# A change to a kernel

A Trainium2 kernel in Tile for eight cores. Each change is traced through the code before it is run; then its result is given, and at the end why.

## The inputs

From the reference program:

~~~python
kernel_name = 'mk_recurrent_d1_jaxref_r2_9564ea'
_drawn_inputs = setup_float32
def setup_float32(seed: int=0):
    np.random.seed(seed)
    _w = jnp.asarray
    def _L0_attn_setup():
        import jax, jax.numpy as jnp
        import numpy as np
        D_MODEL = 1024
        N_HEADS = 16
        HEAD_DIM = D_MODEL // N_HEADS
        SCALE = HEAD_DIM ** (-0.5)
        key = jax.random.key(0)
        ks = jax.random.split(key, 9)
        B, L, D = (4, 2048, D_MODEL)
        s = 1.0 / np.sqrt(D)
        inp = {'x': jax.random.normal(ks[0], (B, L, D), dtype=jnp.float32)}
        inp['Wq'] = jax.random.normal(ks[1], (D, D), dtype=jnp.float32) * s
        inp['bq'] = jnp.zeros((D,), dtype=jnp.float32)
        inp['Wk'] = jax.random.normal(ks[2], (D, D), dtype=jnp.float32) * s
        inp['bk'] = jnp.zeros((D,), dtype=jnp.float32)
        inp['Wv'] = jax.random.normal(ks[3], (D, D), dtype=jnp.float32) * s
        inp['bv'] = jnp.zeros((D,), dtype=jnp.float32)
        inp['Wo'] = jax.random.normal(ks[4], (D, D), dtype=jnp.float32) * s
        inp['bo'] = jnp.zeros((D,), dtype=jnp.float32)
        return inp
    _L0_attn_in = _L0_attn_setup()
    def _L0_ffn_setup():
        import jax, jax.numpy as jnp
        import numpy as np
        E = 8
        K = 2
        CAP = 256
        H = 1024
        F = 4096
        key = jax.random.key(0)
        ks = jax.random.split(key, 6)
        inp = {'hidden_states': jax.random.normal(ks[0], (2, 512, H), jnp.float32), 'router_w': jax.random.normal(ks[1], (E, H), jnp.float32) * (0.01 / np.sqrt(H)), 'w1': jax.random.normal(ks[2], (F, H), jnp.float32) * (1.0 / np.sqrt(H)), 'b1': jax.random.normal(ks[3], (F,), jnp.float32) * 0.01, 'w2': jax.random.normal(ks[4], (H, F), jnp.float32) * (1.0 / np.sqrt(F)), 'b2': jax.random.normal(ks[5], (H,), jnp.float32) * 0.01}
        return inp
    _L0_ffn_in = _L0_ffn_setup()
    _d = {'L0_attn_x': _L0_attn_in['x'], 'L0_attn_Wq': _L0_attn_in['Wq'], 'L0_attn_bq': _L0_attn_in['bq'], 'L0_attn_Wk': _L0_attn_in['Wk'], 'L0_attn_bk': _L0_attn_in['bk'], 'L0_attn_Wv': _L0_attn_in['Wv'], 'L0_attn_bv': _L0_attn_in['bv'], 'L0_attn_Wo': _L0_attn_in['Wo'], 'L0_attn_bo': _L0_attn_in['bo'], 'L0_ffn_router_w': _L0_ffn_in['router_w'], 'L0_ffn_w1': _L0_ffn_in['w1'], 'L0_ffn_b1': _L0_ffn_in['b1'], 'L0_ffn_w2': _L0_ffn_in['w2'], 'L0_ffn_b2': _L0_ffn_in['b2']}
    _x0 = _d['L0_attn_x']
    _d['L0_attn_x'] = jax.random.normal(jax.random.fold_in(jax.random.key(0), 1), (4, 1024, 1024), dtype=_x0.dtype)
    del _x0
    return _d
def setup_float32(seed=0):
    import zlib
    import numpy as np
    out = dict(_drawn_inputs(seed))
    spreads = {'L0_attn_bq': (0.0, 0.432),
     'L0_attn_bk': (0.0, 0.333),
     'L0_attn_bv': (0.0, 0.1),
     'L0_attn_bo': (0.0, 2.0)}
    factors = {'L0_ffn_b1': 8.0, 'L0_ffn_b2': 8.0}
    for name, (base, spread) in spreads.items():
        noise = np.random.default_rng([zlib.crc32(name.encode()), seed]).standard_normal(out[name].shape)
        drawn = base * np.exp(spread * noise) if base else spread * noise
        out[name] = jnp.asarray(drawn.astype(out[name].dtype))
    for name, factor in factors.items():
        out[name] = (out[name] * factor).astype(out[name].dtype)
    return out
def setup_inputs():
    return {k: jnp.asarray(v).astype(jnp.bfloat16) for k, v in setup_float32(0).items()}
~~~

## The kernel

This version passes the check below.

~~~python
import contextlib
import concourse.bass as bass
from concourse import mybir
from concourse.masks import make_identity, make_upper_triangular
ACT = mybir.ActivationFunctionType
ALU = mybir.AluOpType
AX = mybir.AxisListType
BF = mybir.dt.bfloat16
F32 = mybir.dt.float32
U32 = mybir.dt.uint32
I32 = mybir.dt.int32
ALL8 = ("core_a", "core_b", "hbm")
GROUPS = [list(range(8))]
NB = 4
D = 1024
CAP = 256.0
NT = 32
NQ = 4
NG = 2
H = 512
def input_shard_spec():
    return {
        "L0_attn_Wq": (ALL8, None),
        "L0_attn_Wk": (ALL8, None),
        "L0_attn_Wv": (ALL8, None),
        "L0_attn_Wo": ("hbm", None),
        "L0_attn_bq": (ALL8,),
        "L0_attn_bk": (ALL8,),
        "L0_attn_bv": (ALL8,),
        "L0_attn_bo": ("hbm",),
        "L0_ffn_w1": (ALL8, None),
        "L0_ffn_b1": (ALL8,),
        "L0_ffn_w2": (None, ALL8),
        "L0_ffn_b2": ("hbm",),
    }
def kernel(tc, ins, outs):
    nc = tc.nc
    out = outs[0]
    x = ins["L0_attn_x"]
    xrows = x[:, :, :].rearrange("b l d -> (b l) d")
    xhalf = x[:, :, :].rearrange("b l (h d) -> (b l h) d", h=2)
    orows = out[:, :, :].rearrange("b l d -> (b l) d")
    pid_s = nc.sync.partition_id()
    pid_v = nc.vector.partition_id()
    kvd = nc.dram_tensor("kvd", [NB * D, 128], BF)
    TT = nc.vector.tensor_tensor
    TS = nc.vector.tensor_scalar
    STT = nc.vector.scalar_tensor_tensor
    COPY = nc.vector.tensor_copy
    MM = nc.tensor.matmul
    def after(inst, dep):
        tc.add_manual_dep(inst.ins, dep.ins.name, mybir.DependencyInfo(
            mybir.DependencyClass.Sync, mybir.DependencyReason.DATA), reason="pace")
        return inst
    with (
        tc.sbuf_pool(name="const", bufs=1) as cp,
        tc.sbuf_pool(name="big", bufs=1) as bp,
        tc.sbuf_pool(name="work", bufs=2) as wp,
        tc.psum_pool(name="ps", bufs=2) as pp,
        contextlib.ExitStack() as early,
        contextlib.ExitStack() as late,
        tc.manual_schedule(engines={mybir.EngineType.PE}),
    ):
        ep = early.enter_context(tc.sbuf_pool(name="early", bufs=1))
        rwn = ep.tile([8, D], BF, name="rwn")
        nc.scalar.dma_start(out=rwn[:], in_=ins["L0_ffn_router_w"][:, :])
        wnat = {n: ep.tile([128, D], BF, name="n_" + n) for n in ("Wk", "Wv", "Wq")}
        nc.scalar.dma_start(out=wnat["Wk"][:], in_=ins["L0_attn_Wk"][:, :])
        xs = ep.tile([128, NB, D], BF, name="xs")
        for b in range(NB):
            nc.sync.dma_start(out=xs[:, b, :], in_=x[b, bass.ds(pid_s * 128, 128), :])
        nc.sync.dma_start(out=wnat["Wv"][:], in_=ins["L0_attn_Wv"][:, :])
        bias_b = cp.tile([128, 7], BF, name="bias_b")
        for i, n in enumerate(("bq", "bk", "bv")):
            nc.sync.dma_start(out=bias_b[:, i:i + 1], in_=ins["L0_attn_" + n][:].rearrange("(p o) -> p o", o=1))
        nc.sync.dma_start(
            out=bias_b[:, 3:7], in_=ins["L0_ffn_b1"][:].rearrange("(t p) -> p t", p=128),
            allow_slow_non_contiguous=True)
        w1n = ep.tile([128, 4, D], BF, name="w1n")
        w2n = ep.tile([128, 8, 512], BF, name="w2n")
        won = ep.tile([128, 4, D], BF, name="won")
        bob = cp.tile([128, H], BF, name="bob")
        b2b = cp.tile([128, H], BF, name="b2b")
        ident = cp.tile([128, 128], BF, name="ident")
        make_identity(nc, ident[:])
        ones = cp.tile([128, 128], BF, name="ones")
        nc.vector.memset(ones[:], 1.0)
        triu = cp.tile([128, 128], BF, name="triu")
        make_upper_triangular(nc, triu[:])
        trim = cp.tile([128, 128], BF, name="trim")
        nc.gpsimd.tensor_tensor(out=trim[:], in0=triu[:], in1=ones[:], op=ALU.subtract)
        iota = cp.tile([128, 128], BF, name="iota")
        nc.gpsimd.iota(iota[:], [[1, 128]], base=0, channel_multiplier=0, allow_small_or_imprecise_dtypes=True)
        iota8 = cp.tile([128, 8], F32, name="iota8")
        nc.gpsimd.iota(iota8[:], [[1, 8]], base=0, channel_multiplier=0, allow_small_or_imprecise_dtypes=True)
        iotp = cp.tile([128, 1], F32, name="iotp")
        nc.gpsimd.iota(iotp[:], [[0, 1]], base=0, channel_multiplier=1, allow_small_or_imprecise_dtypes=True)
        iott = cp.tile([128, NT], F32, name="iott")
        nc.gpsimd.iota(iott[:], [[1, NT]], base=0, channel_multiplier=0, allow_small_or_imprecise_dtypes=True)
        iotL = cp.tile([128, 4, 16], BF, name="iotL")
        nc.gpsimd.iota(iotL[:], [[0, 4], [1, 16]], base=1, channel_multiplier=0, allow_small_or_imprecise_dtypes=True)
        iotc = cp.tile([128, 4, 2], F32, name="iotc")
        nc.gpsimd.iota(iotc[:], [[0, 4], [1, 2]], base=0, channel_multiplier=0, allow_small_or_imprecise_dtypes=True)
        mhalf = cp.tile([128, 1], F32, name="mhalf")
        nc.vector.memset(mhalf[:], -0.5)
        onesf = cp.tile([128, H], BF, name="onesf")
        nc.vector.memset(onesf[:], 1.0)
        segm = ep.tile([128, 16, NT], BF, name="segm")
        nc.gpsimd.memset(segm[:], 1.0)
        nc.gpsimd.memset(segm[:, :, 0:1], 0.0)
        def blocks(ap, n=8):
            return [ap[:, k * 128:(k + 1) * 128] for k in range(n)]
        def transpose8(dst, srcs, eng):
            ps = pp.tile([128, 8, 128], BF, name="tps", bufs=2)
            for j, s in enumerate(srcs):
                nc.tensor.transpose(ps[:, j, :], s, ident[:])
            if eng == "A":
                return nc.scalar.copy(dst, ps[:, 0:len(srcs), :])
            return COPY(out=dst, in_=ps[:, 0:len(srcs), :])
        def ln_stats(xt, stat, rstd):
            st6 = wp.tile([128, 2, 6], F32, name="st6")
            for h in range(2):
                nc.vector.bn_stats(out=st6[:, h, :], in_=xt[:, h * 512:(h + 1) * 512])
            nc.vector.bn_aggr(out=stat, in_=st6[:])
            TS(out=rstd, in0=stat[:, 1:2], scalar1=1e-5, scalar2=None, op0=ALU.add)
            nc.gpsimd.tensor_tensor(out=rstd, in0=rstd, in1=mhalf[:], op=ALU.pow)
        def ln_apply(xt, stat, rstd):
            xn = wp.tile([128, D], BF, name="xn")
            TS(out=xn[:], in0=xt, scalar1=stat[:, 0:1], scalar2=rstd, op0=ALU.subtract, op1=ALU.mult)
            return xn
        def exchange(dst, src, stream, **kw):
            with tc.collective(replica_groups=GROUPS, shared_outs=[dst], shared_ins=[],
                               sems=1, stream=stream) as cc:
                (recv,) = cc.sems
                inc = cc.remote_dma_broadcast_einops(dst, src, remote_sem=recv, **kw)
                return cc.wait_inc(recv, inc, acquire=[dst], acquire_for_writing=[])
        stat = ep.tile([128, NB, 2], F32, name="stat")
        rstd = ep.tile([128, NB], F32, name="rstd")
        lps = pp.tile([128, NB + 1, 8], F32, name="sm", bufs=1)
        rT = {}
        xnb = {}
        xT = {}
        def raw_T(b, eng):
            rT[b] = ep.tile([128, 8, 128], BF, name="rT", bufs=2)
            transpose8(rT[b][:], blocks(xs[:, b, :]), eng)
        def logits(b):
            for k in range(8):
                MM(lps[:, b, :], lhsT=rT[b][:, k, :], rhs=rwT[:, k, :], start=(k == 0), stop=(k == 7))
        def normalize(b):
            xnb[b] = ln_apply(xs[:, b, :], stat[:, b, :], rstd[:, b:b + 1])
        def send_x(b, eng):
            xo = wp.tile([128, 8, 128], BF, name="xo", bufs=2)
            ev = transpose8(xo[:], blocks(xnb[b]), eng)
            xT[b] = bp.tile([128, 8, 8, 128], BF, name=f"xT{b}", tag="xT", bufs=4)
            exchange(xT[b][:], xo[:], "x", repeat="R p k t -> S p R k t")
            return ev
        ln_stats(xs[:, 0, :], stat[:, 0, :], rstd[:, 0:1])
        normalize(0)
        rwT = ep.tile([128, 8, 8], BF, name="rwT")
        rps = pp.tile([128, 8, 8], BF, name="tps", bufs=2)
        for k in range(8):
            nc.tensor.transpose(rps[:, k, :], rwn[:, k * 128:(k + 1) * 128], ident[:8, :8])
        nc.scalar.copy(rwT[:], rps[:])
        raw_T(0, "A")
        for k in range(8):
            MM(lps[:, NB, :], lhsT=ones[:], rhs=rwT[:, k, :], start=(k == 0), stop=(k == 7))
        send_x(0, "V")
        ln_stats(xs[:, 1, :], stat[:, 1, :], rstd[:, 1:2])
        raw_T(1, "A")
        logits(0)
        ln_stats(xs[:, 2, :], stat[:, 2, :], rstd[:, 2:3])
        raw_T(2, "A")
        logits(1)
        ln_stats(xs[:, 3, :], stat[:, 3, :], rstd[:, 3:4])
        raw_T(3, "A")
        logits(2)
        logits(3)
        lraw = ep.tile([128, NB + 1, 8], F32, name="lraw")
        COPY(out=lraw[:], in_=lps[:])
        lg = ep.tile([128, NB, 8], F32, name="lg")
        top = ep.tile([128, NB, 8], F32, name="top")
        idx = ep.tile([128, NB, 8], U32, name="idx")
        pay = ep.tile([128, NB, 4], F32, name="pay")
        ex4 = ep.tile([128, NB, 8], F32, name="ex4")
        se = ep.tile([128, NB], F32, name="se")
        TT(out=lg[:], in0=lraw[:, NB:NB + 1, :].to_broadcast([128, NB, 8]),
           in1=stat[:, :, 0:1].to_broadcast([128, NB, 8]), op=ALU.mult)
        TT(out=lg[:], in0=lraw[:, 0:NB, :], in1=lg[:], op=ALU.subtract)
        TT(out=lg[:], in0=lg[:], in1=rstd[:].unsqueeze(2).to_broadcast([128, NB, 8]), op=ALU.mult)
        for b in range(NB):
            nc.vector.max(out=top[:, b, :], in_=lg[:, b, :])
        TT(out=ex4[:], in0=top[:], in1=top[:, :, 0:1].to_broadcast([128, NB, 8]), op=ALU.subtract)
        nc.scalar.activation(ex4[:], ex4[:], ACT.Exp)
        for b in range(NB):
            nc.vector.max_index(out=idx[:, b, :], in_max=top[:, b, :], in_values=lg[:, b, :])
        COPY(out=pay[:, :, 0:2], in_=idx[:, :, 0:2])
        nc.vector.tensor_reduce(out=se[:], in_=ex4[:], axis=AX.X, op=ALU.add)
        nc.vector.reciprocal(out=se[:], in_=se[:])
        TT(out=pay[:, :, 2:4], in0=ex4[:, :, 0:2], in1=se[:].unsqueeze(2).to_broadcast([128, NB, 2]), op=ALU.mult)
        pall = ep.tile([128, 8, NB, 4], F32, name="pall")
        exchange(pall[:], pay[:], "r", repeat="R p b v -> S p R b v")
        wT = {}
        def make_wT(n, eng):
            wT[n] = cp.tile([128, 8, 128], BF, name="T_" + n)
            return transpose8(wT[n][:], blocks(wnat[n]), eng)
        make_wT("Wk", "A")
        make_wT("Wv", "A")
        bias = cp.tile([128, 7], F32, name="bias")
        COPY(out=bias[:], in_=bias_b[:])
        normalize(1)
        send_x(1, "V")
        carry = cp.tile([128, NB], F32, name="carry")
        phk = {}
        kvs = {}
        def proj(w, xt, half):
            ps = pp.tile([128, 512], F32, name="mm", bufs=3)
            for k in range(8):
                MM(ps[:], lhsT=wT[w][:, k, :], rhs=xt[:, half * 4:half * 4 + 4, k, :],
                   start=(k == 0), stop=(k == 7))
            return ps
        def phi(ps, col):
            ex = wp.tile([128, 512], BF, name="phe")
            nc.scalar.activation(ex[:], ps[:], ACT.Exp, bias=bias[:, col:col + 1])
            re = wp.tile([128, 512], BF, name="phr")
            act = nc.scalar.activation(re[:], ps[:], ACT.Relu, bias=bias[:, col:col + 1])
            ph = wp.tile([128, 512], BF, name="ph")
            STT(out=ph[:], in0=ex[:], scalar=1.0, in1=re[:], op0=ALU.min, op1=ALU.add)
            return ph, act
        def k_half(b, half):
            phk[b, half], act = phi(proj("Wk", xT[b], half), 1)
            return act
        def v_half(b, half):
            psv = proj("Wv", xT[b], half)
            kv = wp.tile([128, H], F32, name="kv")
            STT(out=kv[:], in0=psv[:], scalar=bias[:, 2:3], in1=phk[b, half][:], op0=ALU.add, op1=ALU.mult,
                accum_out=carry[:, b:b + 1] if half == 0 else None)
            kvs[b, half] = wp.tile([128, H], BF, name="kvs")
            return nc.vector.tensor_tensor_scan(
                out=kvs[b, half][:], data0=onesf[:], data1=kv[:],
                initial=(0.0 if half == 0 else carry[:, b:b + 1]), op0=ALU.mult, op1=ALU.add)
        def kv_store(b, half):
            ps = pp.tile([128, 4, 128], BF, name="kps", bufs=1)
            for j in range(4):
                nc.tensor.transpose(ps[:, j, :], kvs[b, half][:, j * 128:(j + 1) * 128], ident[:])
            kvt = wp.tile([128, 4, 128], BF, name="kvt")
            nc.scalar.copy(kvt[:], ps[:])
            r0 = b * D + half * H
            nc.sync.dma_start(out=kvd[r0:r0 + H, :].rearrange("(j p) c -> p j c", p=128), in_=kvt[:])
        a00 = k_half(0, 0)
        for ft in range(4):
            after(nc.sync.dma_start(out=w1n[:, ft, :], in_=ins["L0_ffn_w1"][ft * 128:(ft + 1) * 128, :]), a00)
        after(nc.sync.dma_start(out=wnat["Wq"][:], in_=ins["L0_attn_Wq"][:, :]), a00)
        pe = ep.tile([128, 4, NT], F32, name="pe")
        COPY(out=pe[:].rearrange("p v (b r) -> p v b r", r=8), in_=pall[:].rearrange("p r b v -> p v b r"))
        oh = ep.tile([128, 16, NT], BF, name="oh")
        for j in range(2):
            TT(out=oh[:, j * 8:(j + 1) * 8, :], in0=iota8[:].unsqueeze(2).to_broadcast([128, 8, NT]),
               in1=pe[:, j, :].unsqueeze(1).to_broadcast([128, 8, NT]), op=ALU.is_equal)
        run = ep.tile([128, 16, NT], BF, name="run")
        nc.vector.tensor_tensor_scan(
            out=run[:].rearrange("p a t -> p (a t)"), data0=segm[:].rearrange("p a t -> p (a t)"),
            data1=oh[:].rearrange("p a t -> p (a t)"), initial=0.0, op0=ALU.mult, op1=ALU.add)
        v_half(0, 0)
        pos = pp.tile([128, 16, NT], F32, name="sm", bufs=1)
        MM(pos[:], lhsT=trim[:], rhs=oh[:], start=True, stop=False)
        MM(pos[:], lhsT=ones[:], rhs=run[:], start=False, stop=False)
        MM(pos[:, 8:16, :], lhsT=ones[:], rhs=run[:, 0:8, NT - 1:NT].to_broadcast([128, 8, NT]),
           start=False, stop=True)
        kp = ep.tile([128, 16, NT], BF, name="kp")
        STT(out=kp[:], in0=pos[:], scalar=CAP, in1=oh[:], op0=ALU.is_le, op1=ALU.mult)
        kj = ep.tile([128, 2, NT], F32, name="kj")
        nc.vector.tensor_reduce(
            out=kj[:], in_=kp[:].rearrange("p (j e) t -> p j t e", j=2), axis=AX.X, op=ALU.add)
        kept = ep.tile([128, NT], BF, name="kept")
        TT(out=kept[:], in0=kj[:, 0, :], in1=kj[:, 1, :], op=ALU.max)
        krun = ep.tile([128, NT], BF, name="krun")
        nc.vector.tensor_tensor_scan(
            out=krun[:], data0=onesf[:, :NT], data1=kept[:], initial=0.0, op0=ALU.mult, op1=ALU.add)
        k_half(0, 1)
        kv_store(0, 0)
        pk = pp.tile([128, 2, NT], F32, name="sm", bufs=1)
        MM(pk[:, 0, :], lhsT=trim[:], rhs=kept[:], start=True, stop=False)
        MM(pk[:, 0, :], lhsT=ones[:], rhs=krun[:], start=False, stop=True)
        MM(pk[:, 1, :], lhsT=ones[:], rhs=kept[:], start=True, stop=True)
        si = ep.tile([128, 3, NT], I32, name="si")
        STT(out=si[:, 0, :], in0=pk[:, 0, :], scalar=127.0, in1=kept[:], op0=ALU.add, op1=ALU.mult)
        TS(out=si[:, 1, :], in0=si[:, 0, :], scalar1=127, scalar2=None, op0=ALU.bitwise_and)
        TS(out=si[:, 2, :], in0=si[:, 0, :], scalar1=7, scalar2=None, op0=ALU.arith_shift_right)
        def mine(ap):
            return ap.rearrange("p (b r) -> p b r", r=8)[:, :, bass.ds(pid_v, 1)]
        hif = ep.tile([128, NB, 1], F32, name="hif")
        COPY(out=hif[:], in_=mine(si[:, 1, :]))
        lof = ep.tile([128, NB, 1], F32, name="lof")
        COPY(out=lof[:], in_=mine(si[:, 2, :]))
        til = ep.tile([128, NB, 1], F32, name="til")
        TS(out=til[:], in0=mine(iott[:]), scalar1=1.0, scalar2=None, op0=ALU.add)
        pj = ep.tile([128, 2, NT], F32, name="pj")
        TT(out=pj[:], in0=kj[:], in1=pe[:, 2:4, :], op=ALU.mult)
        ptok = ep.tile([128, NB, 1], F32, name="ptok")
        TT(out=ptok[:], in0=mine(pj[:, 0, :]), in1=mine(pj[:, 1, :]), op=ALU.add)
        rhsB = ep.tile([128, NB, 3, 16], BF, name="rhsB")
        ohl = ep.tile([128, NB, 16], BF, name="ohl")
        TT(out=ohl[:], in0=iotL[:], in1=lof[:].to_broadcast([128, NB, 16]), op=ALU.is_equal)
        TS(out=rhsB[:, :, 0, :], in0=ohl[:], scalar1=iotp[:, 0:1], scalar2=None, op0=ALU.mult)
        TT(out=rhsB[:, :, 1, :], in0=ohl[:], in1=til[:].to_broadcast([128, NB, 16]), op=ALU.mult)
        TT(out=rhsB[:, :, 2, :], in0=ohl[:], in1=ptok[:].to_broadcast([128, NB, 16]), op=ALU.mult)
        ohh = ep.tile([128, NB, 128], BF, name="ohh")
        for b in range(NB):
            TS(out=ohh[:, b, :], in0=iota[:], scalar1=hif[:, b, 0:1], scalar2=None, op0=ALU.is_equal)
        v_half(0, 1)
        pl = pp.tile([128, 48], F32, name="sm", bufs=1)
        for b in range(NB):
            MM(pl[:], lhsT=ohh[:, b, :], rhs=rhsB[:, b, :, :], start=(b == 0), stop=(b == NB - 1))
        slo = ep.tile([128, 48], BF, name="slo")
        COPY(out=slo[:], in_=pl[:])
        sla = ep.tile([128, 8, 48], BF, name="sla")
        exchange(sla[:], slo[:], "r", repeat="R p v -> S p R v")
        k_half(1, 0)
        kv_store(0, 1)
        sl = ep.tile([128, 3, 16], F32, name="sl")
        nc.vector.tensor_reduce(out=sl[:].rearrange("p v s -> p (v s)"),
                                in_=sla[:].rearrange("p r v -> p v r"), axis=AX.X, op=ALU.add)
        tokf = ep.tile([128, 16], F32, name="tokf")
        STT(out=tokf[:], in0=sl[:, 1, :], scalar=128.0, in1=sl[:, 0, :], op0=ALU.mult, op1=ALU.add)
        tokc = ep.tile([128, 16], F32, name="tokc")
        TS(out=tokc[:], in0=tokf[:], scalar1=-128.0, scalar2=0.0, op0=ALU.add, op1=ALU.max)
        own = ep.tile([128, NG, 1], U32, name="own")
        COPY(out=own[:], in_=tokc[:].rearrange("p (g r) -> p g r", g=NG)[:, :, bass.ds(pid_v, 1)])
        xg = [ep.tile([128, D], BF, name=f"xg{g}") for g in range(NG)]
        gat = []
        for g in range(NG):
            gat.append(nc.gpsimd.indirect_dma_start(
                out=xg[g][:], out_offset=None, in_=xrows,
                in_offset=bass.IndirectOffsetOnAxis(ap=own[:, g, :], axis=0)))
        ix2 = ep.tile([128, 16, 2], F32, name="ix2")
        STT(out=ix2[:], in0=tokc[:].unsqueeze(2).to_broadcast([128, 16, 2]), scalar=2.0,
            in1=iotc[:, 0:1, :].to_broadcast([128, 16, 2]), op0=ALU.mult, op1=ALU.add)
        own2 = cp.tile([128, NQ, 1], U32, name="own2")
        COPY(out=own2[:], in_=ix2[:].rearrange("p (q j) c -> p q (j c)", q=NQ)[:, :, bass.ds(pid_v, 1)])
        hp2 = ep.tile([128, 16, 2], F32, name="hp2")
        TS(out=hp2[:], in0=sl[:, 2, :].unsqueeze(2).to_broadcast([128, 16, 2]),
           scalar1=0.5, scalar2=None, op0=ALU.mult)
        hp = cp.tile([128, NQ, 1], F32, name="hp")
        COPY(out=hp[:], in_=hp2[:].rearrange("p (q j) c -> p q (j c)", q=NQ)[:, :, bass.ds(pid_v, 1)])
        tok = cp.tile([128, 16], U32, name="tok")
        COPY(out=tok[:], in_=tokc[:])
        toks = cp.tile([128, 16], U32, name="toks")
        tk2 = ep.tile([128, 16], F32, name="tk2")
        TS(out=tk2[:], in0=sl[:, 1, :], scalar1=0.5, scalar2=32768.0, op0=ALU.is_lt, op1=ALU.mult)
        STT(out=toks[:], in0=tokf[:], scalar=-128.0, in1=tk2[:], op0=ALU.add, op1=ALU.add)
        fl = ep.tile([128, 2, NT], F32, name="fl")
        STT(out=fl[:, 0, :], in0=pk[:, 1, :], scalar=0.0, in1=iott[:], op0=ALU.is_gt, op1=ALU.mult)
        TS(out=fl[:, 1, :], in0=pk[:, 1, :], scalar1=128.0, scalar2=64.0, op0=ALU.is_ge, op1=ALU.mult)
        TT(out=fl[:, 1, :], in0=fl[:, 1, :], in1=iott[:], op=ALU.add)
        flm = ep.tile([128, 2], F32, name="flm")
        nc.vector.tensor_reduce(out=flm[:, 0:1], in_=fl[:, 0, :], axis=AX.X, op=ALU.max)
        nc.vector.tensor_reduce(out=flm[:, 1:2], in_=fl[:, 1, :], axis=AX.X, op=ALU.min)
        fli = cp.tile([128, 2], I32, name="fli")
        COPY(out=fli[:], in_=flm[:])
        normalize(2)
        send_x(2, "V")
        v_half(1, 0)
        k_half(1, 1)
        kv_store(1, 0)
        gstat = cp.tile([128, NG, 2], F32, name="gstat")
        grstd = cp.tile([128, NG], F32, name="grstd")
        gT = []
        def send_g(g):
            ln_stats(xg[g][:], gstat[:, g, :], grstd[:, g:g + 1])
            xn = ln_apply(xg[g][:], gstat[:, g, :], grstd[:, g:g + 1])
            xo = wp.tile([128, 8, 128], BF, name="xo", bufs=2)
            ev = transpose8(xo[:], blocks(xn), "V")
            gT.append(bp.tile([128, 8, 8, 128], BF, name=f"gT{g}", tag="xT", bufs=4))
            exchange(gT[g][:], xo[:], "x", repeat="R p k t -> S p R k t")
            return ev
        v_half(1, 1)
        send_g(0)
        kv_store(1, 1)
        make_wT("Wq", "A")
        k_half(2, 0)
        w1T = cp.tile([128, 4, 8, 128], BF, name="w1T")
        ev = send_g(1)
        after(nc.sync.dma_start(out=w2n[:], in_=ins["L0_ffn_w2"][:, :].rearrange("(t p) f -> p t f", p=128)), ev)
        v_half(2, 0)
        for ft in range(4):
            ev = transpose8(w1T[:, ft, :, :], blocks(w1n[:, ft, :]), "AV"[ft % 2])
        after(nc.sync.dma_start(out=won[:], in_=ins["L0_attn_Wo"][:, :].rearrange("(t p) d -> p t d", p=128)), ev)
        after(nc.sync.dma_start(out=bob[:], in_=ins["L0_attn_bo"][:].partition_broadcast(128)), ev)
        after(nc.sync.dma_start(out=b2b[:], in_=ins["L0_ffn_b2"][:].partition_broadcast(128)), ev)
        normalize(3)
        send_x(3, "V")
        kv_store(2, 0)
        last = nc.values_load(fli[0:1, 0:1], min_val=0, max_val=NT - 1,
                              skip_runtime_bounds_check_because="a tile index from a max over 0..31")
        def kv_half(b, half):
            k_half(b, half)
            v_half(b, half)
            kv_store(b, half)
        with tc.If(last >= 20):
            kv_half(2, 1)
            with tc.If(last >= 24):
                kv_half(3, 0)
                with tc.If(last >= 28):
                    kv_half(3, 1)
        first = nc.sync.value_load(fli[0:1, 1:2], min_val=0, max_val=127)
        copies = iter(range(NT))
        def copy_tile(dep):
            t = next(copies, None)
            if t is not None:
                after(nc.sync.dma_start(
                    out=orows[t * 128:(t + 1) * 128, :], in_=xrows[t * 128:(t + 1) * 128, :], cond=(first <= t)), dep)
        w2T = cp.tile([128, 4, D], BF, name="w2T")
        for hh in range(4):
            ps = pp.tile([128, 4, 2, 128], BF, name="tps", bufs=2)
            for ft in range(4):
                for j in range(2):
                    nc.tensor.transpose(ps[:, ft, j, :], w2n[:, 2 * hh + j, ft * 128:(ft + 1) * 128], ident[:])
            o = w2T[:, :, hh * 256:(hh + 1) * 256]
            if hh % 2:
                COPY(out=o, in_=ps[:].rearrange("p f j h -> p f (j h)"))
            else:
                nc.scalar.copy(o, ps[:].rearrange("p f j h -> p f (j h)"))
        woT = cp.tile([128, 8, H], BF, name="woT")
        for et in range(4):
            transpose8(woT[:, :, et * 128:(et + 1) * 128], blocks(won[:, et, :]), "AV"[et % 2])
        early.close()
        lp = late.enter_context(tc.sbuf_pool(name="late", bufs=1, reuse_waits="tile"))
        xf = [lp.tile([128, H], BF, name=f"xf{q}") for q in range(NQ)]
        kvg, pq, ctr, hT, s2 = {}, {}, {}, {}, {}
        def gather_kv(g):
            kvg[g] = lp.tile([128, 8, 128], BF, name="kvg", bufs=2)
            for r in range(8):
                nc.gpsimd.indirect_dma_start(
                    out=kvg[g][:, r, :], out_offset=None, in_=kvd[:, :],
                    in_offset=bass.IndirectOffsetOnAxis(ap=tok[:, g * 8 + r:g * 8 + r + 1], axis=0))
        def gather_x(q):
            nc.gpsimd.indirect_dma_start(
                out=xf[q][:], out_offset=None, in_=xhalf,
                in_offset=bass.IndirectOffsetOnAxis(ap=own2[:, q, :], axis=0))
        def q_proj(g):
            pq[g] = [phi(proj("Wq", gT[g], half), 0)[0] for half in range(2)]
        def context(g):
            kps = pp.tile([128, 8, 128], BF, name="tps", bufs=2)
            for r in range(8):
                nc.tensor.transpose(kps[:, r, :], kvg[g][:, r, :], ident[:])
            ctx = lp.tile([128, 4, 2, 2, 128], BF, name="ctx")
            for half in range(2):
                STT(out=ctx[:, :, 0, half, :], in0=kps[:, half * 4:half * 4 + 4, :], scalar=0.125,
                    in1=pq[g][half][:].rearrange("p (r t) -> p r t", t=128), op0=ALU.mult, op1=ALU.mult)
            nc.gpsimd.tensor_copy(out=ctx[:, :, 1, :, :], in_=ctx[:, :, 0, :, :])
            ctr[g] = lp.tile([128, 8, 2, 128], BF, name="ctr", bufs=2)
            exchange(ctr[g][:], ctx[:].rearrange("p j c h t -> p (j c) h t"), "c",
                     rearrange="R p S h t -> S p R h t")
        def ffn1(q):
            hT[q] = lp.tile([128, 4, H], BF, name="hT", bufs=2)
            for ft in range(4):
                ps = pp.tile([128, 512], F32, name="mm", bufs=3)
                for k in range(8):
                    MM(ps[:], lhsT=w1T[:, ft, k, :], rhs=gT[q // 2][:, (q % 2) * 4:(q % 2) * 4 + 4, k, :],
                       start=(k == 0), stop=(k == 7))
                act = nc.scalar.activation(hT[q][:, ft, :], ps[:], ACT.Gelu, bias=bias[:, 3 + ft:4 + ft])
                copy_tile(act)
        def ffn2(q):
            yt = lp.tile([128, 4, 2, H], BF, name="yt", bufs=2)
            for j in range(4):
                for c in range(2):
                    ps = pp.tile([128, 512], F32, name="mm", bufs=3)
                    for ft in range(4):
                        MM(ps[:], lhsT=hT[q][:, ft, j * 128:(j + 1) * 128], rhs=w2T[:, ft, c * H:c * H + H],
                           start=(ft == 0), stop=(ft == 3))
                    if c:
                        ev = COPY(out=yt[:, j, c, :], in_=ps[:])
                    else:
                        ev = nc.scalar.copy(yt[:, j, c, :], ps[:])
                    copy_tile(ev)
            yr = lp.tile([128, 8, H], BF, name="yr", bufs=2)
            exchange(yr[:], yt[:].rearrange("p j c e -> p (j c) e"), "y", rearrange="R p S e -> S p R e")
            return yr
        def out_proj(q):
            sps = pp.tile([128, H], F32, name="sps", bufs=1)
            for r in range(8):
                MM(sps[:], lhsT=ctr[q // 2][:, r, q % 2, :], rhs=woT[:, r, :], start=(r == 0), stop=(r == 7))
            s2[q] = lp.tile([128, H], F32, name="s2", bufs=2)
            TT(out=s2[q][:], in0=sps[:], in1=bob[:], op=ALU.add)
        def finish(q, yr):
            TT(out=yr[:, 0:4, :], in0=yr[:, 0:4, :], in1=yr[:, 4:8, :], op=ALU.add)
            TT(out=yr[:, 0:2, :], in0=yr[:, 0:2, :], in1=yr[:, 2:4, :], op=ALU.add)
            f = lp.tile([128, H], F32, name="f")
            TT(out=f[:], in0=yr[:, 0, :], in1=yr[:, 1, :], op=ALU.add)
            TT(out=f[:], in0=f[:], in1=b2b[:], op=ALU.add)
            th = lp.tile([128, H], F32, name="th")
            nc.scalar.activation(th[:], f[:], ACT.Tanh, scale=hp[:, q, 0:1])
            STT(out=f[:], in0=th[:], scalar=1.0, in1=f[:], op0=ALU.add, op1=ALU.mult)
            STT(out=f[:], in0=f[:], scalar=hp[:, q, 0:1], in1=s2[q][:], op0=ALU.mult, op1=ALU.mult)
            res = lp.tile([128, H], BF, name="res", bufs=2)
            TT(out=res[:], in0=f[:], in1=xf[q][:], op=ALU.add)
            og = lp.tile([128, 8, H], BF, name="og", bufs=2)
            exchange(og[:], res[:], "o", repeat="R p e -> S p R e")
            return og
        def scatter(q, og):
            for j in range(4):
                sc = nc.gpsimd.indirect_dma_start(
                    out=orows, out_offset=bass.IndirectOffsetOnAxis(
                        ap=toks[:, q * 4 + j:q * 4 + j + 1], axis=0),
                    in_=og[:, 2 * j:2 * j + 2, :].rearrange("p c e -> p (c e)"), in_offset=None,
                    bounds_check=NB * D - 1, oob_is_err=False)
                tc.declare_no_dep(sc.ins, group="scatter", reason="distinct rows")
                tc.add_to_no_dep_group("scatter", sc.ins)
        q_proj(0)
        gather_kv(0)
        ffn1(0)
        context(0)
        gather_x(0)
        gather_x(1)
        y0 = ffn2(0)
        q_proj(1)
        gather_kv(1)
        ffn1(1)
        context(1)
        out_proj(0)
        gather_x(2)
        gather_x(3)
        o0 = finish(0, y0)
        y1 = ffn2(1)
        out_proj(1)
        ffn1(2)
        scatter(0, o0)
        o1 = finish(1, y1)
        out_proj(2)
        y2 = ffn2(2)
        scatter(1, o1)
        ffn1(3)
        out_proj(3)
        o2 = finish(2, y2)
        y3 = ffn2(3)
        scatter(2, o2)
        o3 = finish(3, y3)
        scatter(3, o3)
~~~

## The check

Each version is built for the chip and then run in the instruction-level simulator with its race detector on. The run must end, and the outputs must be finite and agree with the reference within bounds. A version can fail by a data race, a semaphore race, a deadlock, NaN or inf, wrong values, a read of memory that it has not written, or a refusal by the build. The simulator fills memory that was never written with NaN and refuses most reads of bytes that still belong to an earlier tile. Tile gives a tile its slot at its first write; tiles of one tag take their slots in the order in which the code first writes them, while other ready work may be reordered; a deadlock over slots is found when the kernel is built.

## Change 1, to the kernel above

~~~diff
--- before.py
+++ after.py
@@ -59,7 +59,8 @@
         tc.psum_pool(name="ps", bufs=2) as pp,
         contextlib.ExitStack() as early,
         contextlib.ExitStack() as late,
-        tc.manual_schedule(engines={mybir.EngineType.PE}),
+        tc.manual_schedule(engines={mybir.EngineType.PE, mybir.EngineType.DVE,
+                                    mybir.EngineType.Activation, mybir.EngineType.Pool}),
     ):
         ep = early.enter_context(tc.sbuf_pool(name="early", bufs=1))
         rwn = ep.tile([8, D], BF, name="rwn")
@@ -117,10 +118,15 @@
             if eng == "A":
                 return nc.scalar.copy(dst, ps[:, 0:len(srcs), :])
             return COPY(out=dst, in_=ps[:, 0:len(srcs), :])
-        def ln_stats(xt, stat, rstd):
-            st6 = wp.tile([128, 2, 6], F32, name="st6")
-            for h in range(2):
-                nc.vector.bn_stats(out=st6[:, h, :], in_=xt[:, h * 512:(h + 1) * 512])
+        def ln_part(xt, h, st6=None):
+            if st6 is None:
+                st6 = wp.tile([128, 2, 6], F32, name="st6")
+            nc.vector.bn_stats(out=st6[:, h, :], in_=xt[:, h * 512:(h + 1) * 512])
+            return st6
+        def ln_stats(xt, stat, rstd, st6=None):
+            if st6 is None:
+                st6 = ln_part(xt, 0)
+            ln_part(xt, 1, st6)
             nc.vector.bn_aggr(out=stat, in_=st6[:])
             TS(out=rstd, in0=stat[:, 1:2], scalar1=1e-5, scalar2=None, op0=ALU.add)
             nc.gpsimd.tensor_tensor(out=rstd, in0=rstd, in1=mhalf[:], op=ALU.pow)
@@ -155,7 +161,9 @@
             exchange(xT[b][:], xo[:], "x", repeat="R p k t -> S p R k t")
             return ev
         ln_stats(xs[:, 0, :], stat[:, 0, :], rstd[:, 0:1])
+        part = ln_part(xs[:, 1, :], 0)
         normalize(0)
+        ln_stats(xs[:, 1, :], stat[:, 1, :], rstd[:, 1:2], part)
         rwT = ep.tile([128, 8, 8], BF, name="rwT")
         rps = pp.tile([128, 8, 8], BF, name="tps", bufs=2)
         for k in range(8):
@@ -165,7 +173,6 @@
         for k in range(8):
             MM(lps[:, NB, :], lhsT=ones[:], rhs=rwT[:, k, :], start=(k == 0), stop=(k == 7))
         send_x(0, "V")
-        ln_stats(xs[:, 1, :], stat[:, 1, :], rstd[:, 1:2])
         raw_T(1, "A")
         logits(0)
         ln_stats(xs[:, 2, :], stat[:, 2, :], rstd[:, 2:3])
@@ -307,6 +314,9 @@
         ohh = ep.tile([128, NB, 128], BF, name="ohh")
         for b in range(NB):
             TS(out=ohh[:, b, :], in0=iota[:], scalar1=hif[:, b, 0:1], scalar2=None, op0=ALU.is_equal)
+        fl = ep.tile([128, 2, NT], F32, name="fl")
+        STT(out=fl[:, 0, :], in0=pk[:, 1, :], scalar=0.0, in1=iott[:], op0=ALU.is_gt, op1=ALU.mult)
+        TS(out=fl[:, 1, :], in0=pk[:, 1, :], scalar1=128.0, scalar2=64.0, op0=ALU.is_ge, op1=ALU.mult)
         v_half(0, 1)
         pl = pp.tile([128, 48], F32, name="sm", bufs=1)
         for b in range(NB):
@@ -348,9 +358,6 @@
         tk2 = ep.tile([128, 16], F32, name="tk2")
         TS(out=tk2[:], in0=sl[:, 1, :], scalar1=0.5, scalar2=32768.0, op0=ALU.is_lt, op1=ALU.mult)
         STT(out=toks[:], in0=tokf[:], scalar=-128.0, in1=tk2[:], op0=ALU.add, op1=ALU.add)
-        fl = ep.tile([128, 2, NT], F32, name="fl")
-        STT(out=fl[:, 0, :], in0=pk[:, 1, :], scalar=0.0, in1=iott[:], op0=ALU.is_gt, op1=ALU.mult)
-        TS(out=fl[:, 1, :], in0=pk[:, 1, :], scalar1=128.0, scalar2=64.0, op0=ALU.is_ge, op1=ALU.mult)
         TT(out=fl[:, 1, :], in0=fl[:, 1, :], in1=iott[:], op=ALU.add)
         flm = ep.tile([128, 2], F32, name="flm")
         nc.vector.tensor_reduce(out=flm[:, 0:1], in_=fl[:, 0, :], axis=AX.X, op=ALU.max)
@@ -365,21 +372,23 @@
         gstat = cp.tile([128, NG, 2], F32, name="gstat")
         grstd = cp.tile([128, NG], F32, name="grstd")
         gT = []
-        def send_g(g):
+        def norm_g(g):
             ln_stats(xg[g][:], gstat[:, g, :], grstd[:, g:g + 1])
-            xn = ln_apply(xg[g][:], gstat[:, g, :], grstd[:, g:g + 1])
+            return ln_apply(xg[g][:], gstat[:, g, :], grstd[:, g:g + 1])
+        def send_g(g, xn):
             xo = wp.tile([128, 8, 128], BF, name="xo", bufs=2)
             ev = transpose8(xo[:], blocks(xn), "V")
             gT.append(bp.tile([128, 8, 8, 128], BF, name=f"gT{g}", tag="xT", bufs=4))
             exchange(gT[g][:], xo[:], "x", repeat="R p k t -> S p R k t")
             return ev
+        xn = norm_g(0)
         v_half(1, 1)
-        send_g(0)
+        send_g(0, xn)
         kv_store(1, 1)
         make_wT("Wq", "A")
         k_half(2, 0)
         w1T = cp.tile([128, 4, 8, 128], BF, name="w1T")
-        ev = send_g(1)
+        ev = send_g(1, norm_g(1))
         after(nc.sync.dma_start(out=w2n[:], in_=ins["L0_ffn_w2"][:, :].rearrange("(t p) f -> p t f", p=128)), ev)
         v_half(2, 0)
         for ft in range(4):
~~~

### Trace

1. The hunks in order.
 - `manual_schedule` grows from PE to PE, DVE, Activation and Pool. Those four queues now follow code order; SP stays free.
 - `ln_stats` is split into `ln_part` and `ln_stats`. It touches tag `st6` (work pool, 2 slots).
 - The statistics of batch 1 move ahead of `send_x(0)`. They touch `st6`, `stat[:, 1, :]` and `rstd[:, 1:2]`.
 - `fl` and its two reads of `pk[:, 1, :]` move ahead of `v_half(0, 1)` and `pl`. They touch PSUM tag `sm` (1 slot).
 - The old `fl` lines go; the in-place add of `iott` and the two reduces stay.
 - `send_g` is split into `norm_g` and `send_g`, and `norm_g(0)` moves ahead of `v_half(1, 1)`. Tags touched include `st6`, `xn` and `xo`.

2. With four fixed queues, the general danger is a tag whose tile N+bufs is first written, in code order, before the last access of tile N. A free DVE could hoist the late reader; a fixed DVE cannot. Each tag therefore needs its order counted.

3. Tag `sm`, one slot, tiles `lps`, `pos`, `pk`, `pl`.
 - `lps` is last read by `COPY(out=lraw[:], in_=lps[:])`, before `pos`.
 - `pos` is last read by the STT into `kp`, before `pk`.
 - `pk` is read by `STT(out=si[:, 0, :], in0=pk[:, 0, :]...` and by the two `fl` lines. In the old text the `fl` lines stood after `MM(pl[:], ...)`. Would that close a cycle under fixed queues? It would: `pl` needs the slot of `pk`, whose release needs `fl`. `fl` would follow `COPY(out=slo[:], in_=pl[:])` on DVE.
 - The diff puts both `fl` reads before `v_half(0, 1)` and so before `pl`. The line left behind, `TT(out=fl[:, 1, :], in0=fl[:, 1, :], in1=iott[:]`, reads only SBUF. No reader of `pk` remains after `pl`, and this potential cycle is gone.

4. Values of `fl`. `pk[:, 1, :]` is complete after its single matmul with start and stop. `iott` was written by the early Pool iota. Row 0 is (count > 0) times tile index; row 1 is 64 or 0, then plus the index. No line between the new and old places writes `fl`, `iott` or `pk`. The reduces see the same numbers. Each moved instruction has one PSUM tensor input at most, as the PSUM page of the Trainium skill requires of VectorE.

5. Tag `st6`, two slots.
 - `ln_stats(xs0)` enters with `st6=None`. `ln_part(xt, 0)` makes tile 0 and writes [:, 0, :]; `ln_part(xt, 1, st6)` writes [:, 1, :]; `bn_aggr` reads both.
 - `part` is tile 1 with half 0 of batch 1. After `normalize(0)`, `ln_stats(..., part)` skips the creation and fills half 1, then aggregates. Both halves are written before `bn_aggr`.
 - Batch 2 makes tile 2, whose slot needs tile 0, and tile 0 was last read by the first `bn_aggr`. No tile is made between `part` and its use, so the slots suffice.

6. Could batch 1's statistics disturb `normalize(0)`? The latter reads `stat[:, 0, :]` and `rstd[:, 0:1]`; the moved lines write column 1. The Pool `pow` on `rstd[:, 1:2]` reads `mhalf`, written by an earlier DVE memset. The DVE-Pool-DVE chain for `rstd` runs through tile dependencies. The vector page warns that program order alone does not protect a same-engine read after write; these are ordinary tracked accesses, with no critical section, and none loses its tile.

7. Tag `xn`, two slots: x0, x1, x2, g0, g1, x3. `norm_g(0)` makes tile 3, which takes the slot of x1. The transposes in `send_x(1)` read that tile much earlier. `v_half(1, 1)` makes no `xn`. `send_g(0, xn)` then transposes exactly that tile. `norm_g(1)` is evaluated as an argument just before its send, and wants the slot of x2, already sent.
 `xg[0]` is written by the gather before `norm_g(0)`, and `gstat`, `grstd` exist before the call. The name `xn` at kernel level clashes with nothing later.

8. Tag `rT`, two slots. The order is raw 0, raw 1, logits 0, raw 2, logits 1, raw 3, logits 2, logits 3. Tile 2's ACT copy needs `logits(0)`, earlier on PE; tile 3's needs `logits(1)`, earlier also. That order is free of inversion.

9. Work tiles of the K/V path, two slots each.
 - `ph`: k(0,0), v(0,0), k(0,1), v(0,1), k(1,0), v(1,0), k(1,1), v(1,1), k(2,0), v(2,0). At most one is live. `q_proj(0)` makes two and `context(0)` reads both before `q_proj(1)`.
 - `kvs`: tile (0,1) is written after the transposes of (0,0); (1,0) follows `kv_store(0, 1)`; (1,1) follows `kv_store(1, 0)`. At most one is live.
 - `phe`, `phr`, `kv` are consumed by the next DVE instructions; `kvt` by an SP DMA whose only inputs are earlier.
 - PSUM `tps` (2), `kps` (1), `mm` (3), `sps` (1): each is filled and drained inside one helper. With `sm` that is 8 banks, as before.

10. Tag `xT`, four slots: xT0, xT1, xT2, gT0, gT1, xT3. gT1 takes the slot of xT0, last read in `v_half(0, 1)`. xT3 takes that of xT1, last read by `v_half(1, 1)`. Both precede the exchange, on every core.

11. Late pool.
 - `s2` (2): tile 2 in `out_proj(2)` follows `finish(0)`; tile 3 follows `finish(1)`.
 - `hT` (2): tile 2 in `ffn1(2)` follows `ffn2(0)`; tile 3 follows `ffn2(1)`.
 - `yr` (2): y2 follows `finish(0)`, and y3 follows `finish(1)`.
 - `og` (2): o2 needs `scatter(0)`, which stands earlier; o3 needs `scatter(1)`, also earlier.
 - `ctx`, `f`, `th` (1) are used serially, and the early tiles' last accesses all precede `early.close()`.

12. Across cores and queues: can a fixed Pool or DVE wait on something later? Each exchange waits for sends at the same code point on the peers and for destination slots freed earlier in the code. The branches on `last` come from `fli`, computed from data every core holds alike. Copies 28 to 31 come in `ffn2(2)`, after `scatter(0)` and before `scatter(1)`; their `after` dependencies name earlier ACT or DVE instructions. All edges point backward in code. Which engine holds the exchange's wait is not printed, but the backward direction holds for any of them.

13. Weighing. No fault was met. The riskiest access is the read of `pk[:, 1, :]` under a one-slot tag with DVE now fixed; the moved `STT(out=fl[:, 0, :], in0=pk[:, 1, :]...` ahead of `pl` closes it. The remaining doubt is how the builder treats collectives and `If` blocks with four fixed engines. The forecast is a build without a slot cycle and unchanged values.

Verdict before the run: it passes the check (chance of passing: 87 in 100).

### Result

The version passed the check.

## Why change 1 passed

A near version deadlocked:

~~~text
concourse.bass_interp.DeadlockException: Deadlock detected!
Tile sm_502 (needed by I-503, InstMatmult from kernel.py::320) is waiting for a slot of tag 'sm' (without tag= or offset=, a tile's tag is its name) of pool 'ps' (bufs=1); all of that tag's slots are held by sm_460.
If the tiles on a line above must be live at the same time, raise bufs= for their tag or give some of them another tag.
Core 0, ins I-504, InstMatmult from kernel.py::320 deadlocked waiting for instruction I-503, InstMatmult from kernel.py::320 to start in instruction I-504
[cut]
~~~

From that version to this one:

~~~diff
--- before.py
+++ after.py
@@ -315,4 +315,7 @@
         for b in range(NB):
             TS(out=ohh[:, b, :], in0=iota[:], scalar1=hif[:, b, 0:1], scalar2=None, op0=ALU.is_equal)
+        fl = ep.tile([128, 2, NT], F32, name="fl")
+        STT(out=fl[:, 0, :], in0=pk[:, 1, :], scalar=0.0, in1=iott[:], op0=ALU.is_gt, op1=ALU.mult)
+        TS(out=fl[:, 1, :], in0=pk[:, 1, :], scalar1=128.0, scalar2=64.0, op0=ALU.is_ge, op1=ALU.mult)
         v_half(0, 1)
         pl = pp.tile([128, 48], F32, name="sm", bufs=1)
@@ -356,7 +359,4 @@
         TS(out=tk2[:], in0=sl[:, 1, :], scalar1=0.5, scalar2=32768.0, op0=ALU.is_lt, op1=ALU.mult)
         STT(out=toks[:], in0=tokf[:], scalar=-128.0, in1=tk2[:], op0=ALU.add, op1=ALU.add)
-        fl = ep.tile([128, 2, NT], F32, name="fl")
-        STT(out=fl[:, 0, :], in0=pk[:, 1, :], scalar=0.0, in1=iott[:], op0=ALU.is_gt, op1=ALU.mult)
-        TS(out=fl[:, 1, :], in0=pk[:, 1, :], scalar1=128.0, scalar2=64.0, op0=ALU.is_ge, op1=ALU.mult)
         TT(out=fl[:, 1, :], in0=fl[:, 1, :], in1=iott[:], op=ALU.add)
         flm = ep.tile([128, 2], F32, name="flm")
~~~

The easiest place to break was PSUM tag `sm`, one slot shared in turn by `lps`, `pos`, `pk` and `pl`. With DVE in `manual_schedule`, its instructions keep code order.

In the near version both `fl` reads of `pk[:, 1, :]` stood after `COPY(out=slo[:], in_=pl[:])`. `MM(pl[:], ...)` needed the slot, the slot needed the `fl` reads, and on DVE those came behind the `slo` copy, which needs `pl`. The message says sm_502, wanted by matmult I-503, waits while sm_460 holds the slot. These are `pl` and `pk`: counted from the hunk header, line 320 of the near version is `MM(pl[:], ...)`, and `pk` is the tile of the tag just before `pl`. I-504 comes from the same line, so it is a later `pl` matmul, held behind I-503.

The passing version writes `fl` from `pk` before `v_half(0, 1)` and `pl`. The line left later, the add of `iott`, reads SBUF only. In the original kernel DVE was not fixed, so the scheduler could place those reads before the `slo` copy.

The deciding rule comes from the message and the stated slot rule: a one-slot tag needs every reader of the old tile ahead, on a fixed queue, of whatever depends on the new one. Tile found the cycle at build, so nothing reached a chip.

The trace in hindsight. The forecast was right. Step 3 decided it: it found the cycle that the near version hit, and the lines that remove it.

Step 9 is false in "each is filled and drained inside one helper": `rps` and the `w2T` loop's `ps` stand outside any helper, and `proj` fills an `mm` tile that `phi` or `v_half` drains. Its bank total of 8 is right.

Step 12 is false in "Each exchange waits for sends": `cc.wait_inc` here only declares the count, and later accesses to the acquired buffer wait. Its doubt about which engine holds the wait rested on unprinted lines, and by default `cc.wait_inc` itself holds none. Its copies 28 to 31 in `ffn2(2)` recount correctly. The pass settles, for the build and simulator, the doubt about collectives and `If` blocks with four fixed engines.

To carry over. When an engine is added to `manual_schedule`, check each one-slot tag: every read of the old tile on that engine must stand, in code order, before the first instruction there that depends on the next tile of the tag.
